# A change to a kernel

A Trainium2 kernel in raw Bass. Each change is traced through the code before it is run; then its result is given, and at the end why.

## The inputs

From the reference program:

~~~python
kernel_name = 'mk_xattn_ffn_d2_seqx_r8_957b13'
~~~

The reference program's inputs, by name, type and shape:

~~~text
x: float32 [4, 256, 256]
ctx_1024: float32 [4, 256, 128]
fside_BxSx2_0: float32 [4, 256, 2]
L0_xattn_Wq: float32 [256, 256]
L0_xattn_Wkv: float32 [128, 512]
L0_xattn_Wout: float32 [256, 256]
L0_xattn_bout: float32 [256]
L0_ffn_router_weight: float32 [16, 256]
L0_ffn_e_bias: float32 [16]
L0_ffn_w_up: float32 [16, 256, 128]
L0_ffn_w_down: float32 [16, 128, 256]
L0_ffn_shared_up: float32 [256, 512]
L0_ffn_shared_down: float32 [512, 256]
L1_xattn_Wq: float32 [256, 256]
L1_xattn_bq: float32 [256]
L1_xattn_Wk: float32 [128, 256]
L1_xattn_bk: float32 [256]
L1_xattn_Wv: float32 [128, 256]
L1_xattn_bv: float32 [256]
L1_xattn_Wkv_dca: float32 [128, 512]
L1_xattn_bkv_dca: float32 [512]
L1_xattn_qn_w: float32 [16]
L1_xattn_qn_b: float32 [16]
L1_xattn_kn_w: float32 [16]
L1_xattn_kn_b: float32 [16]
L1_xattn_kn_dca_w: float32 [16]
L1_xattn_kn_dca_b: float32 [16]
L1_xattn_Wo: float32 [256, 256]
L1_xattn_bo: float32 [256]
L1_ffn_gate_w: float32 [60, 256]
L1_ffn_shared_gate_w: float32 [1, 256]
L1_ffn_w13: float32 [60, 352, 256]
L1_ffn_w2: float32 [60, 256, 176]
L1_ffn_se_gate_up_w: float32 [1408, 256]
L1_ffn_se_down_w: float32 [256, 704]
~~~

## The kernel

This version passes the check below. Parts that the changes do not touch are left out, as marked.

~~~python
from contextlib import ExitStack
import numpy as np
import concourse.bass as bass
from concourse import mybir
from concourse.alu_op_type import AluOpType as ALU
ACT = mybir.ActivationFunctionType
F32 = mybir.dt.float32
BF16 = mybir.dt.bfloat16
U32 = mybir.dt.uint32
AX_X = mybir.AxisListType.X
P = 128
D = 256
KD = D // P
B = 4
S = 256
T = B * S
NT = T // P
QT = S // P
TILES = NT // 2
HT = T // 2
CD = 128
G = 8
# ... lines 23 to 51 left out
class Chain:
    def __init__(self, eng, sem, base=0):
        self.eng, self.sem, self.base, self.n = eng, sem, base, 0
    def link(self, ins):
        self.n += 1
        ins.then_inc(self.sem, 1)
        self.eng.wait_ge(self.sem, self.base + self.n)
class Mem:
# ... lines 60 to 69 left out
    def clear_sems(self, dve):
        for s in self.old_sems:
            dve.sem_clear(s)
        self.old_sems = []
# ... lines 74 to 92 left out
        ins = nc.vector.bn_aggr(m.mv[:, i, :], m.bn[:, i, :])
# ... lines 94 to 104 left out
        ins = nc.vector.bn_aggr(m.mv[:, i, :], m.bn[:, i, :])
# ... lines 106 to 116 left out
        ins = nc.tensor.transpose(m.ps[:, bank, c * P:(c + 1) * P], src[:, c * P:(c + 1) * P], m.ident[:])
# ... lines 118 to 120 left out
        ins = nc.scalar.activation(dst[:, c, i * P:(i + 1) * P], m.ps[:, bank, c * P:(c + 1) * P], ACT.Identity,
                                   bias=bias[:, c:c + 1])
# ... lines 123 to 128 left out
        ins = nc.tensor.matmul(out, xT[:, c, i * P:(i + 1) * P], w[:, c, :], start=(c == 0),
                               stop=(c == KD - 1 and bias is None))
    if bias is not None:
        ins = nc.tensor.matmul(out, ones, bias, start=False, stop=True)
    return ins
SPLITS = [(src, half, th) for src in ("k", "q") for th in range(2) for half in range(KD)]
# ... lines 135 to 141 left out
def split_tensor(nc, pe, m, s, tiles_ready, parts_taken):
    src, half, th = SPLITS[s]
    tile = m.k_tm if src == "k" else m.q_tm
    pe.wait_ge(tiles_ready, (0 if src == "k" else NT) + 4 * th + 4)
# ... lines 146 to 148 left out
        ins = nc.tensor.transpose(m.ps[:, SPLIT_BANKS[s % SB], j * P:(j + 1) * P],
                                  tile[:, 4 * th + j, half * P:(half + 1) * P], m.ident[:])
    return ins
def split_writes(sp, m, stacks, s, part_dma):
    src, half, th = SPLITS[s]
# ... lines 154 to 157 left out
def prep_l0(nc, m, io, block, ctx):
# ... lines 159 to 169 left out
    step, xn_ready, xt_ps, xt_ready = sem("step"), sem("xn_ready"), sem("xt_ps"), sem("xt_ready")
# ... lines 171 to 176 left out
    ps = m.ps
# ... lines 178 to 209 left out
    def _(pe):
# ... lines 211 to 223 left out
        for i in range(NT + 1):
# ... lines 225 to 230 left out
            if i < NT:
# ... lines 232 to 234 left out
                transpose_tile(nc, m, 2 + i % 2, m.xn[:, i, :]).then_inc(xt_ps, 1)
# ... lines 236 to 244 left out
    def _(dve):
# ... lines 246 to 260 left out
        for n in range(2 * NT):
# ... lines 262 to 269 left out
            src = ps[:, (0 if k_side else 4) + i % 2, 0:D].rearrange("p (h a e) -> p h (a e)", h=32, a=4)
            src = src.rearrange("p h (a e) -> p h a e", a=4)
# ... lines 272 to 283 left out
    def _(act):
# ... lines 285 to 292 left out
        for i in range(NT):
# ... lines 294 to 297 left out
            act.wait_ge(xt_ps, i + 1)
# ... lines 299 to 322 left out
def split_scalar(nc, act, m, splits, split_ps, part_dma, hi_ready, rest_ready, mid_ready):
    def high(s):
# ... lines 325 to 327 left out
        nc.scalar.copy(m.part[:, s % SB, 0, :], m.ps[:, SPLIT_BANKS[s % SB], :]).then_inc(hi_ready, 1)
    high(splits[0])
    for s in splits:
# ... lines 331 to 333 left out
        nc.scalar.copy(m.part[:, s % SB, 1, :], m.rest[:, s % SB, :]).then_inc(mid_ready, 1)
# ... lines 335 to 357 left out
def load_side(eng, m, lay, dst, src, loaded, u, b):
    bt, g = u // lay.groups, u % lay.groups
    GT, hd = G // lay.row_tiles, lay.hd
    for k in range(lay.row_tiles):
        row, dims = k * P // 2, (g * G + k * GT) * hd
# ... lines 363 to 372 left out
def load_ones(pool, m, io, lay, ks):
    for b in range(UNIT_BUFS[lay.name]):
        for k in range(lay.row_tiles):
            row = k * P // 2
            pool.dma_start(ks[row + lay.rows:row + lay.krows, b, :, :],
                           io[lay.name + "_ones"][:, 0:G // lay.row_tiles, :]).then_inc(m.ones_ld[lay.name], 16)
def attention(nc, m, lay, io, block, w_dram, b_dram, v_bias=None, late=None):
# ... lines 380 to 382 left out
    ps = m.ps
    CT = 4 // SH
# ... lines 385 to 391 left out
    GT = G // RT
    with ExitStack() as ctx:
# ... lines 394 to 410 left out
        s_ps, s_max, step, neg_ready = sem("s_ps"), sem("s_max"), sem("step"), sem("neg_ready")
        negT_ps, negT_ready, t_ps, t_exp = sem("negT_ps"), sem("negT_ready"), sem("t_ps"), sem("t_exp")
        weighed, sums_copied, tok_ps, tok_used = sem("weighed"), sem("sums_copied"), sem("tok_ps"), sem("tok_used")
        inverted, weighted = sem("inverted"), sem("weighted")
        normalised = weighted if SH == 1 else sem("normalised")
        ow, ob = m.k_tm[:, 0:KD, :], m.k_tm[:, KD, :]
        ow_ld, ob_ld = sem("ow_ld"), sem("ob_ld")
        at_ps, at_ready, out_ps, out_used = (sem(n) for n in ("at_ps", "at_ready", "out_ps", "out_used"))
# ... lines 419 to 451 left out
        def _(pool):
            nc.gpsimd.memset(zero_row, 0.0).then_inc(zero_row_set, 1)
            def normalise(c):
# ... lines 455 to 460 left out
                for q in range(QT):
                    dst = m.attn[:, bt * QT + q, col:col + HG * hd]
                    weight = bcast(rec[:, c % 2, q, :], 2, hd)
                    if SH == 1:
                        out = dst.rearrange("p (k c n e) -> p k c n e", k=2, c=2, n=2)[:, :, c % 2, :, :]
                        src = sums[:, q, :, 0, 0:hd].rearrange("p (k n) e -> p k n e", k=2)
                        weight = weight.rearrange("p (k n) e -> p k n e", k=2)
                    else:
                        out = ctxv[:, c % 2, q, :, :].rearrange("p (n s) e -> p n s e", s=SH)
                        src = sums[:, q, :, :, 0:hd]
                        weight = weight.rearrange("p (n s) e -> p n s e", s=SH)
                    ins = nc.gpsimd.tensor_tensor(out, src, weight, ALU.mult)
                ins.then_inc(weighted, 1)
                if SH == 2:
                    pool.wait_ge(weighted, c + 1)
# ... lines 476 to 484 left out
        def _(pe):
            turned = [0]
            maxed = [0]
            def scores(n, k):
# ... lines 489 to 497 left out
                _, row, col = lay.place(i, k)
                for qt in range(QT):
                    ins = nc.tensor.matmul(ps[:, score_bank(n) + k, qt * S:(qt + 1) * S],
                                           qs[row:row + R, u % NBUF, col, qt * P:(qt + 1) * P],
                                           ks[row:row + R, u % NBUF, col, :], start=True, stop=True)
# ... lines 503 to 516 left out
            def shifted_scores(n):
# ... lines 518 to 523 left out
                for kt in range(QT):
                    for k in range(2):
                        _, row, col = lay.place(i, k)
                        ins = nc.tensor.matmul(ps[:, 2 + 2 * (n % 2) + k, kt * S:(kt + 1) * S],
                                               ks[row:row + lay.krows, b, col, kt * P:(kt + 1) * P],
                                               qs[row:row + lay.krows, b, col, :], start=True, stop=True)
                ins.then_inc(t_ps, 1)
            def values(c):
# ... lines 532 to 534 left out
                for kt in range(QT):
                    for j in range(CT):
                        n, k = CT // 2 * c + j % (CT // 2), j // (CT // 2)
                        head = n // UP % GR * G + lay.place(n % UP, k)[0]
                        row = j * P // CT
                        ins = nc.tensor.matmul(ps[row:row + W, 6, (c % 2) * S:(c % 2 + 1) * S],
# ... lines 541 to 543 left out
            def token_sums(c):
# ... lines 545 to 549 left out
                for q in range(QT):
                    ins = nc.tensor.transpose(ps[:, 7, q * P:(q + 1) * P],
                                              sumsT[:, gi % 2, (c % 2) * S + q * P:(c % 2) * S + (q + 1) * P],
                                              m.ident[:])
# ... lines 554 to 564 left out
            def projected(i):
# ... lines 566 to 570 left out
                matmul_tile(nc, ps[:, out_bank(i) + 1, 0:D], m.xT, i, ow).then_inc(out_ps, 1)
# ... lines 572 to 616 left out
        def _(dve):
            chain = Chain(dve, step)
            def maxima(n):
                u, i = n // UP, n % UP
                for k in range(2):
# ... lines 622 to 624 left out
                    for s, (lo, hi) in enumerate(cuts):
# ... lines 626 to 637 left out
            def inverses(c):
                dve.wait_ge(tok_used, c + 1)
                if c >= 2:
                    dve.wait_ge(weighted, c - 1)
# ... lines 642 to 649 left out
            def added(i):
                bank = NT // 2 + 1 if i == NT - 1 else 1
                dve.wait_ge(out_ps, i + 1)
# ... lines 653 to 688 left out
            m.clear_sems(dve)
# ... lines 690 to 692 left out
        def _(act):
            def maxima_rows(u):
# ... lines 695 to 697 left out
                nc.scalar.copy(negT[:, u % 2, :], ps[0:2 * SH * G, 7, 384:512].bitcast(BF16)
# ... lines 699 to 706 left out
            def copied_sums(gi):
# ... lines 708 to 710 left out
                nc.scalar.copy(sumsT[:, gi % 2, :], ps[:, 6, :]).then_inc(sums_copied, 1)
            def token_copy(c):
                act.wait_ge(tok_ps, c + 1)
                if c >= 2:
                    act.wait_ge(weighted, c - 1)
                nc.scalar.copy(tok[:, c % 2, :, :].rearrange("p q r -> p (q r)"), ps[:, 7, 0:QT * P]
# ... lines 717 to 754 left out
def route_and_experts_l0(nc, m, io):
    with ExitStack() as ctx:
# ... lines 757 to 768 left out
        hot, den = sb("hot", [2, NT, E0]), sb("den", [NT])
        ld, step, root_in, root_out, xn_ready, xt_ps, xt_ready, logit_ps, score_ready = (sem(n) for n in (
            "ld", "step", "root_in", "root_out", "xn_ready", "xt_ps", "xt_ready", "logit_ps", "score_ready"))
        sup, sdown, ysh = sb("sup", [SH0, KD, I0]), sb("sdown", [SH0, D]), sb("ysh", [4, D])
        relu, hid = sb("relu", [2, HT]), sb("hid", [2, HT])
        up_ps, relu_done, hid_done, down_ps, y_copied, added = (sem(n) for n in (
            "up_ps", "relu_done", "hid_done", "down_ps", "y_copied", "added"))
# ... lines 776 to 793 left out
        ps = m.ps
# ... lines 795 to 824 left out
        def _(pe):
            transpose_and_project(nc, pe, m, xn_ready, xt_ps, xt_ready, rw, E0, logit_ps, 6, ld, 64)
# ... lines 827 to 835 left out
            def outputs(n):
                half, e = n // SH0, n % SH0
                pe.wait_ge(hid_done, n + 1)
                for t in range(4):
                    if half and e == 0:
                        pe.wait_ge(y_copied, t + 1)
                    ins = nc.tensor.matmul(ps[:, 2 + t, 0:D], hid[:, n % 2, t * P:(t + 1) * P], sdown[:, e, :],
                                           start=(e == 0), stop=(e == SH0 - 1))
                ins.then_inc(down_ps, 1)
# ... lines 845 to 855 left out
            for n in range(2 * SH0):
                if n + 1 < 2 * SH0:
                    hidden(n + 1)
                outputs(n)
# ... lines 860 to 871 left out
            def routed_outputs(n):
                pe.wait_ge(e_hid_done, n + 1)
                for t in range(4):
                    if n == 0:
                        pe.wait_ge(y_copied, NT)
# ... lines 877 to 901 left out
            def queries(n):
                if n in (20, 21):
# ... lines 904 to 906 left out
                    for t in (2 * p, 2 * p + 1):
                        for c in range(KD):
                            ins = nc.tensor.transpose(ps[:, 6 + p, (t % 2 * KD + c) * P:(t % 2 * KD + c + 1) * P],
                                                      m.xn[:, t, c * P:(c + 1) * P], m.ident[:])
# ... lines 911 to 929 left out
        def _(pool):
# ... lines 931 to 942 left out
            def add_half(half):
                for t in range(4):
                    pool.wait_ge(y_copied, 4 * half + t + 1)
                    i = 4 * half + t
                    nc.gpsimd.tensor_tensor(m.xs[:, i, :], m.xs[:, i, :], ysh[:, t, :], ALU.add).then_inc(added, 1)
            for n in range(2 * SH0):
# ... lines 949 to 951 left out
                nc.gpsimd.tensor_tensor(hid[:, n % 2, :], relu[:, n % 2, :], relu[:, n % 2, :], ALU.mult
                                        ).then_inc(hid_done, 1)
# ... lines 954 to 963 left out
        def _(act):
            layernorm_scalar(nc, act, m, root_in, root_out)
            for i in range(NT):
                act.wait_ge(xt_ps, i + 1)
# ... lines 968 to 971 left out
            def copied_values(i):
                act.wait_ge(v_ps, i + 1)
                for a in range(1 + i % 2):
                    ins = nc.scalar.copy(m.v1[:, i, :, a * (hd + 1):a * (hd + 1) + hd],
                                         ps[:, 7, a * D:(a + 1) * D].rearrange("p (h e) -> p h e", h=H))
                ins.then_inc(v_copied, 1)
            def copy_half(half):
                act.wait_ge(down_ps, SH0 * (half + 1))
                for t in range(4):
                    if half:
                        act.wait_ge(added, t + 1)
                    nc.scalar.copy(ysh[:, t, :], ps[:, 2 + t, 0:D]).then_inc(y_copied, 1)
            for n in range(2 * SH0):
                act.wait_ge(up_ps, n + 1)
                if n >= 2:
                    act.wait_ge(hid_done, n - 1)
# ... lines 988 to 1024 left out
            def queries(n):
# ... lines 1026 to 1029 left out
                if n in (21, 22):
                    p = n - 21
                    act.wait_ge(qh_turned, p + 1)
                    for t in (2 * p, 2 * p + 1):
                        ins = nc.scalar.copy(m.xT[:, :, t * P:(t + 1) * P], ps[:, 6 + p, t % 2 * D:(t % 2 + 1) * D
# ... lines 1035 to 1059 left out
        def _(dve):
            chain = Chain(dve, step)
# ... lines 1062 to 1078 left out
            same_earlier = hot[:, 0, :, :].rearrange("p i (g h) -> p i g h", g=GRP)
# ... lines 1080 to 1083 left out
            link(v.tensor_tensor(hot[:, 0, :, :].rearrange("p i (g h) -> p (i g) h", g=GRP),
                                 biased[:].rearrange("p i (g h) -> p (i g) h", g=GRP),
                                 bcast(gsum[:], 2, GSZ), ALU.mult))
            link(v.tensor_scalar(masked[:], hot[:, 0, :, :], 0.0, None, ALU.add))
            top_indices(nc, link, masked, top8, idx8, idxf)
            for j in range(2):
                ins = v.tensor_tensor(hot[:, j, :, :], bcast(iota[:], 1, NT), bcast(idxf[:, :, j], 2, E0), ALU.is_equal)
            link(ins)
            link(v.tensor_tensor(masked[:], hot[:, 0, :, :], hot[:, 1, :, :], ALU.add))
# ... lines 1093 to 1114 left out
            def keys(n):
# ... lines 1116 to 1144 left out
                if n == 2:
                    m.clear_sems(dve)
# ... lines 1147 to 1199 left out
def transpose_and_project(nc, pe, m, xn_ready, xt_ps, xt_ready, w, n, logit_ps, bank, loaded, count):
    for i in range(NT):
# ... lines 1202 to 1204 left out
        transpose_tile(nc, m, i % 2, m.xn[:, i, :]).then_inc(xt_ps, 1)
# ... lines 1206 to 1208 left out
        ins = matmul_tile(nc, m.ps[:, bank, i * n:(i + 1) * n], m.xT, i, w)
# ... lines 1210 to 1212 left out
        ins = nc.vector.max(top8[:, i, :], values[:, i, :])
    link(ins)
    for i in range(NT):
        ins = nc.vector.max_index(idx8[:, i, :], top8[:, i, :], values[:, i, :])
# ... lines 1217 to 1227 left out
def split1_tensor(nc, pe, m, tile, s, scaled):
    _, half, th = SPLITS[s]
    pe.wait_ge(scaled, th + 1)
    for j in range(4):
        ins = nc.tensor.transpose(m.ps[:, SPLIT1_BANKS[s], j * P:(j + 1) * P],
                                  tile[:, 4 * th + j, half * P:(half + 1) * P], m.ident[:])
# ... lines 1234 to 1236 left out
        ins = nc.scalar.activation(by_batch(m.part[:, s % SB, 0, :])[:, :, lo:hi],
                                   by_batch(m.ps[:, SPLIT1_BANKS[s], :])[:, :, lo:hi], ACT.Identity,
                                   bias=m.norm_T[:, NORM_B[which]:NORM_B[which] + 1],
                                   scale=m.norm_T[:, NORM_W[which]:NORM_W[which] + 1])
# ... lines 1241 to 1243 left out
        ins = nc.vector.scalar_tensor_tensor(by_batch(m.rest[:, s % SB, :])[:, :, lo:hi],
                                             by_batch(m.ps[:, SPLIT1_BANKS[s], :])[:, :, lo:hi],
                                             m.norm_T[:, NORM_W[which]:NORM_W[which] + 1],
                                             by_batch(m.part[:, s % SB, 0, :])[:, :, lo:hi], ALU.mult, ALU.subtract)
# ... lines 1248 to 1250 left out
        ins = nc.scalar.activation(by_batch(m.part[:, s % SB, 1, :])[:, :, lo:hi],
                                   by_batch(m.rest[:, s % SB, :])[:, :, lo:hi], ACT.Identity,
                                   bias=m.norm_T[:, NORM_B[which]:NORM_B[which] + 1])
# ... lines 1254 to 1256 left out
        ins = nc.vector.scalar_tensor_tensor(by_batch(m.part[:, s % SB, 2, :])[:, :, lo:hi],
                                             by_batch(m.rest[:, s % SB, :])[:, :, lo:hi],
                                             m.norm_T[:, NORM_B[which]:NORM_B[which] + 1],
                                             by_batch(m.part[:, s % SB, 1, :])[:, :, lo:hi], ALU.add, ALU.subtract)
# ... lines 1261 to 1267 left out
def load_kv1(sp, m, io, kw, vw, pmask, vb, loaded, small):
    main = P - DCA
    for dst, src in ((kw[:, 0, :], io["L1_wmain"][:, 0:D]), (kw[:, 1, :], io["L1_xattn_Wkv_dca"][:, 0:D]),
# ... lines 1271 to 1274 left out
        sp.dma_start(dst, src).then_inc(loaded, 16)
    for dst, src in ((pmask, "pmask"), (m.norm_T, "L1_norm_T"), (vb, "L1_vb_T")):
        sp.dma_start(dst[:], io[src]).then_inc(small, 16)
class LateQueries:
    def __init__(self, nc, m, ctx):
# ... lines 1280 to 1286 left out
        (self.step, self.root_in, self.root_out, self.xn_ready, self.turned, self.copied, self.q_ps, self.cent) = (
            sem(n) for n in ("step", "root_in", "root_out", "xn_ready", "turned", "copied", "q_ps", "cent"))
# ... lines 1289 to 1292 left out
    def tensor_turned(self, pe, p):
        nc, m = self.nc, self.m
        pe.wait_ge(self.xn_ready, 2 * p + 2)
        for t in (2 * p, 2 * p + 1):
            for c in range(KD):
                ins = nc.tensor.transpose(m.ps[:, 6 + p, (t % 2 * KD + c) * P:(t % 2 * KD + c + 1) * P],
                                          m.xn[:, TILES + t, c * P:(c + 1) * P], m.ident[:])
# ... lines 1300 to 1306 left out
    def tensor_split(self, pe, n):
# ... lines 1308 to 1310 left out
        for j in range(TILES):
            ins = self.nc.tensor.transpose(m.ps[:, 6 + n, j * P:(j + 1) * P],
                                           m.q_tm[:, TILES + j, half * P:(half + 1) * P], m.ident[:])
# ... lines 1314 to 1318 left out
    def scalar_copied(self, act, p):
        m = self.m
        act.wait_ge(self.turned, p + 1)
        for t in (2 * p, 2 * p + 1):
            i = TILES + t
            ins = self.nc.scalar.copy(m.xT[:, :, i * P:(i + 1) * P], m.ps[:, 6 + p, t % 2 * D:(t % 2 + 1) * D].rearrange(
# ... lines 1325 to 1392 left out
E1, I1, TOP1 = 60, 176, 4
I1S = 704
CH = -(-I1S // P)
LAST = I1S - (CH - 1) * P
HC = I1 // 2
HCP = 96
HALF, FULL = 64, 96
BASE = E1 // 4 * 3
ROUND, FURTHER = 8, 3
FIRST = BASE + ROUND
BLOCKS = FIRST + FURTHER * ROUND
OVER = 2 * (BLOCKS - BASE)
MARKS = -(-(T - FULL) // HALF)
SPARE = -(-BLOCKS // TOP1)
EARLY = 12
RING = 24
PAIRS = EARLY // 2
ROWS = TOP1 * T
HALVES = 2
UNITS = HALVES * CH
# ... lines 1413 to 1419 stand in the diff
    return (m.ew13, m.ew2, s) if s < EARLY else (m.ew13b, m.ew2b, s - EARLY)
def ring_loads(q):
    counts = 0
    for p in range(q % (RING // 2), q + 1, RING // 2):
        counts += 32 if 2 * p < E1 else 64
    return counts
def tenants(b):
    if b >= BASE:
        w = E1 + 2 * (b - BASE)
        return ((0, HALF, w), (HALF, HALF, w + 1))
    g, r = divmod(b, 3)
    if r < 2:
        return ((0, HALF, 4 * g + 2 * r), (HALF, HALF, 4 * g + 2 * r + 1))
    return tuple((k * (FULL - HALF), FULL - HALF, 4 * g + k) for k in range(4))
def pair_first(b):
# ... lines 1435 to 1440 stand in the diff
    rest = 3 * P * (e // 4) + 2 * P + (FULL - HALF) * (e % 4) - HALF - whole
    return np.stack([whole, rest, BASE * P - FULL - whole - rest]).astype(np.float32)
def load_weights(eng, m, io, b):
    w13, w2, s = ring_slot(m, b)
    sem = m.ew_loaded[b % RING // 2]
    for w, dram in ((w13, "L1_w13"), (w2, "L1_w2")):
        eng.dma_start(w[:, s:s + 2, :, :].rearrange("p a c n -> p a (c n)"), io[dram][b:b + 2, :, :].rearrange(
            "a p n -> p a n")).then_inc(sem, 16)
def load_further(sp, m, io, b):
    for a in (b, b + 1):
        w13, w2, s = ring_slot(m, a)
# ... lines 1452 to 1456 left out
def further_blocks(nc, link, m, flat, over_f, incl):
    v, iota, own = nc.vector, m.iota, 2 * ROUND
# ... lines 1459 to 1466 left out
def fetch_rows(nc, m, b):
    nc.gpsimd.indirect_dma_start(m.xg[:, b % XBUF, :], None, m.x_rows, bass.IndirectOffsetOnAxis(m.token[:, b:b + 1], 0)
                                 ).then_inc(m.x_loaded[b % XBUF], 16)
def route_shared_l1(nc, m, io, block, ctx):
# ... lines 1471 to 1479 left out
    hot = sb("hot", [TOP1, NT, E1])
# ... lines 1481 to 1487 left out
    at_low, at_blk = sb("at_low", [2, TOP1, P]), sb("at_blk", [2, TOP1, 2 * BLOCKS])
    blk_flat = at_blk[:].rearrange("p a j n -> p (a j n)")
    many = blk_flat[:, 0:E1 * MARKS].rearrange("p (e n) -> p e n", e=E1)
    row_f, empty = at_low[:, 0, 0, 0:BLOCKS], sb("empty", [BLOCKS])
    over_f = sb("over_f", [1 + OVER])
    hid, lin = sb("hid", [HBUF, TILES * P]), sb("lin", [2, TILES * P])
    zeros_bf = sb("zeros_bf", [2 * D], BF16, parts=1)
    ysh = m.xg[:, FETCH:FETCH + YSH, :]
    zero_row = ysh[0:SPARE, 0, :]
    ld, step, root_in, root_out, xn_ready, xt_ps, xt_ready, logit_ps, logit_ready, exp_in, exp_out = (
        sem(n) for n in ("ld", "step", "root_in", "root_out", "xn_ready", "xt_ps", "xt_ready", "logit_ps",
                         "logit_ready", "exp_in", "exp_out"))
    mask_ready, rank_ps, gate_ready, slot_ready, blk_ready, table_ps, row_ready = (sem(n) for n in (
        "mask_ready", "rank_ps", "gate_ready", "slot_ready", "blk_ready", "table_ps", "row_ready"))
    gu_ps, silu_done, hid_done, y_ps, y_copied, added, zero_set, zero_sent = (sem(n) for n in (
        "gu_ps", "silu_done", "hid_done", "y_ps", "y_copied", "added", "zero_set", "zero_sent"))
# ... lines 1504 to 1509 stand in the diff
    m.flat = [t[:].rearrange("p a b c -> p (a b c)") for t in (hot, at_low, at_blk)]
    ps = m.ps
    @block.sync
    def _(sp):
        sp.dma_start(gw[:], io["L1_gates_T"].rearrange("(c p) n -> p c n", p=P)).then_inc(ld, 16)
        sp.dma_start(m.iota[:], io["iota"].partition_broadcast(P)).then_inc(ld, 16)
        sp.dma_start(upper[:], io["upper"]).then_inc(ld, 16)
        sp.dma_start(dest[:], io["dest"]).then_inc(ld, 16)
        sp.dma_start(empty[:], io["empty"].partition_broadcast(P)).then_inc(ld, 16)
        sp.dma_start(starts[:], io["starts"].partition_broadcast(P)).then_inc(ld, 16)
        for c in range(CH):
# ... lines 1521 to 1523 left out
            if c == 1:
                sp.dma_start(sw2[:, 0:CH - 1, :], io["L1_shared_w2"][0:(CH - 1) * P, :].rearrange(
                    "(c p) n -> p c n", p=P)).then_inc(sw2_loaded, 16)
                sp.dma_start(sw2[0:LAST, CH - 1, :], io["L1_shared_w2"][(CH - 1) * P:I1S, :]
# ... lines 1528 to 1535 left out
    def _(pe):
        def gate_up(q):
            h, c = q // CH, q % CH
            if h == 0:
                pe.wait_ge(sw_loaded[c], 16)
            if q >= 2:
                pe.wait_ge(silu_done, q - 1)
            for a in range(2 if c < CH - 1 else 1):
                if a == 1 and q in TABLE_INSIDE:
                    table(TABLE_INSIDE[q])
                own = slice((2 * c + a) * P, (2 * c + a + 1) * P)
                for k in range(KD):
                    ins = nc.tensor.matmul(ps[:, 2 * (q % 2) + a, :], sw13[:, k, own],
                                           m.xT[:, k, h * TILES * P:(h + 1) * TILES * P],
                                           start=(k == 0), stop=(k == KD - 1))
            ins.then_inc(gu_ps, 1)
        def outputs(q):
            h, c = q // CH, q % CH
            rows = P if c < CH - 1 else LAST
            pe.wait_ge(hid_done, q + 1)
            if q == 0:
                pe.wait_ge(sw2_loaded, 32)
            for t in range(TILES):
                if c == 0 and h > 0:
                    pe.wait_ge(y_copied, (h - 1) * TILES + t // 2 * 2 + 2)
                if c == 0 and t % 2 == 0:
                    nc.tensor.matmul(ps[:, 4 + t // 2, :], zeros_bf[:, 0:P], zeros_bf[:], start=True, stop=False)
                nc.tensor.matmul(ps[:, 4 + t // 2, (t % 2) * D:(t % 2 + 1) * D],
                                 hid[0:rows, q % HBUF, t * P:(t + 1) * P], sw2[0:rows, c, :],
                                 start=False, stop=(c == CH - 1 and t % 2 == 1)).then_inc(y_ps, 1)
# ... lines 1566 to 1575 left out
        def table(i):
            pe.wait_ge(blk_ready, i + 1)
            for j in range(TOP1):
                ins = nc.tensor.matmul(ps[:, 6, 0:2 * BLOCKS], at_low[:, i % 2, j, :], at_blk[:, i % 2, j, :],
                                       start=(i == 0 and j == 0), stop=(i == NT - 1 and j == TOP1 - 1))
            ins.then_inc(table_ps, 1)
        for i in range(NT):
# ... lines 1583 to 1585 left out
            transpose_tile(nc, m, 4 + i % 2, m.xn[:, i, :]).then_inc(xt_ps, 1)
# ... lines 1587 to 1591 left out
        gate_up(0)
        gate_up(1)
        for q in range(UNITS):
            if q + 2 < UNITS:
                gate_up(q + 2)
            if q + 2 in TABLE_BEHIND:
                table(TABLE_BEHIND[q + 2])
            if q < UNITS - 1:
                outputs(q)
# ... lines 1601 to 1604 left out
        m.last_outputs = lambda: outputs(UNITS - 1)
    @block.scalar
    def _(act):
        def silu(q):
            b, last = 2 * (q % 2), q % CH == CH - 1
            rows, up = (slice(0, LAST), ps[LAST:2 * LAST, b, :]) if last else (slice(0, P), ps[:, b + 1, :])
            act.wait_ge(gu_ps, q + 1)
            if q >= 2:
                act.wait_ge(hid_done, q - 1)
            if q >= HBUF:
                act.wait_ge(y_ps, TILES * (q - HBUF + 1))
            nc.scalar.activation(hid[rows, q % HBUF, :], ps[rows, b, :], ACT.Silu)
            nc.scalar.copy(lin[rows, q % 2, :], up).then_inc(silu_done, 1)
        def shared_tile(i):
            act.wait_ge(y_ps, TILES * (CH * (i // TILES + 1) - 1) + i % TILES // 2 * 2 + 2)
# ... lines 1620 to 1624 left out
            nc.scalar.activation(ysh[:, i % YSH, :], ps[:, 4 + i % TILES // 2, i % 2 * D:(i % 2 + 1) * D], ACT.Identity,
                                 scale=m.gate[:, i:i + 1]).then_inc(y_copied, 1)
        layernorm_scalar(nc, act, m, root_in, root_out)
        for i in range(NT):
            act.wait_ge(xt_ps, i + 1)
# ... lines 1630 to 1633 left out
        nc.scalar.activation(hot[:, 1, :, :], hot[:, 0, :, :], ACT.Exp).then_inc(exp_out, 1)
        silu(0)
        silu(1)
        for q in range(2, UNITS):
            silu(q)
# ... lines 1639 to 1646 left out
    def _(pool):
        def multiply(q):
            rows = slice(0, P if q % CH < CH - 1 else LAST)
            pool.wait_ge(silu_done, q + 1)
            nc.gpsimd.tensor_tensor(hid[rows, q % HBUF, :], hid[rows, q % HBUF, :], lin[rows, q % 2, :], ALU.mult
                                    ).then_inc(hid_done, 1)
        def add_tile(i):
            pool.wait_ge(y_copied, i + 1)
            nc.gpsimd.tensor_tensor(m.xs[:, i, :], m.xs[:, i, :], ysh[:, i % YSH, :], ALU.add).then_inc(added, 1)
        nc.gpsimd.memset(zero_row, 0.0).then_inc(zero_set, 1)
        for q in range(UNITS):
            multiply(q)
# ... lines 1659 to 1670 left out
    def _(dve):
        chain = Chain(dve, step)
# ... lines 1673 to 1685 left out
        v.tensor_tensor(hot[:, 0, :, :], lg, bcast(top[:], 2, E1), ALU.subtract).then_inc(exp_in, 1)
        dve.wait_ge(exp_out, 1)
        link(v.tensor_reduce(total[:], hot[:, 1, :, :], AX_X, ALU.add))
        link(v.reciprocal(top[:], total[:]))
        link(v.tensor_tensor(prob[:], hot[:, 1, :, :], bcast(top[:], 2, E1), ALU.mult))
        top_indices(nc, link, prob, topw, idx8, idxf)
        for j in range(TOP1):
            ins = v.tensor_tensor(hot[:, j, :, :], bcast(iota[:, 0:E1], 1, NT), bcast(idxf[:, :, j], 2, E1),
                                  ALU.is_equal)
        link(ins)
        v.tensor_tensor(slot_of, hot[:, 0, :, :], hot[:, 1, :, :], ALU.add)
        link(v.tensor_tensor(prob[:], hot[:, 2, :, :], hot[:, 3, :, :], ALU.add))
# ... lines 1698 to 1701 left out
        link(v.tensor_tensor(many, bcast(count[:], 2, MARKS), bcast(marks[:], 1, E1), ALU.is_gt))
        link(v.tensor_reduce(extra[:], many, AX_X, ALU.add))
# ... lines 1704 to 1712 left out
        link(v.tensor_tensor(hot[:], hot[:], bcast(slot_of, 1, TOP1), ALU.mult))
        link(v.tensor_reduce(picked[:], hot[:], AX_X, ALU.add))
# ... lines 1715 to 1720 left out
        for i in range(NT):
            if i >= 2:
                dve.wait_ge(table_ps, i - 1)
            v.tensor_tensor(at_low[:, i % 2, :, :], bcast(iota[:], 1, TOP1), bcast(low[:, :, i], 2, P), ALU.is_equal)
            for j in range(TOP1):
                for a, val in enumerate((value[:, j, i:i + 1], topw[:, i, j:j + 1])):
                    ins = v.tensor_scalar(at_blk[:, i % 2, j, a * BLOCKS:(a + 1) * BLOCKS], iota[:, 0:BLOCKS],
                                          blk[:, j, i:i + 1], val, ALU.is_equal, ALU.mult)
            ins.then_inc(blk_ready, 1)
        dve.wait_ge(table_ps, NT)
        link(v.tensor_tensor(row_f, ps[:, 6, 0:BLOCKS], empty[:], ALU.add))
        link(v.tensor_copy(m.row[:], row_f))
        v.tensor_scalar(m.token[:], m.row[:], 2, None, ALU.logical_shift_right).then_inc(row_ready, 1)
        v.tensor_copy(m.row_w[:], ps[:, 6, BLOCKS:2 * BLOCKS]).then_inc(m.table_read, 1)
        further_blocks(nc, link, m, blk_flat, over_f, incl)
def routed_l1(nc, m, io, block, ctx, out):
    def sem(n):
# ... lines 1738 to 1747 stand in the diff
    y_settled = sem("y_settled")
    settled_mark = act_g[0:1, 0, 0:1]
# ... lines 1750 to 1773 stand in the diff
        def load(b, end):
            q = pair_first(b)
            if q is not None and q >= RING // 2:
                sp.wait_ge(y_ps, pair_last(q - RING // 2) + 1)
                if 2 * q < E1:
# ... lines 1779 to 1785 stand in the diff
            if b >= XBUF:
                pool.wait_ge(xt_ps, b - XBUF + 1)
            fetch_rows(nc, m, b)
        def send(b):
            pool.wait_ge(y_done, b + 1)
            nc.gpsimd.indirect_dma_start(m.y_rows, bass.IndirectOffsetOnAxis(m.row[:, b:b + 1], 0),
                                         yb[:, b % YBUF, :], None).then_inc(y_sent[b % YBUF], 16)
        def step(b, end):
            if b + FETCH < end:
                fetch(b + FETCH)
            send(b)
            if b == end - 1:
# ... lines 1798 to 1912 stand in the diff
        return m.sem("cs_" + n)
    fetched = [sem(f"fetched{i}") for i in range(NT)]
    step, total = sem("step"), sem("total")
    tiles = m.y_rows[0:ROWS, :].rearrange("(i p j) d -> i p j d", p=P, j=TOP1)
    out_tiles = out.rearrange("b (i p) d -> (b i) p d", p=P)
    @block.sync
    def _(sp):
        sp.wait_ge(y_settled, 1)
        for i in range(0, NT, 2):
            sp.dma_start(yt[i], tiles[i]).then_inc(fetched[i], 16)
        for i in range(NT):
# ... lines 1924 to 1932 left out
    def _(dve):
        link = Chain(dve, step).link
# ... lines 1935 to 1939 left out
def build(nc, io, out):
    with ExitStack() as ctx:
# ... lines 1942 to 1948 left out
        m.ident = m.sb("ident", [P, P])
# ... lines 1950 to 1953 left out
        m.ew13 = m.sb("ew13", [P, EARLY, KD, 2 * I1])
# ... lines 1955 to 1960 left out
        m.row, m.row_w = m.sb("row", [P, BLOCKS], U32), m.sb("row_w", [P, BLOCKS])
# ... lines 1962 to 1964 left out
        m.ps = ctx.enter_context(nc.psum_tensor("ps", [P, 8, 512], F32))
# ... lines 1966 to 1999 left out
        with ExitStack() as scope:
            m.ew13b = m.sb("ew13b", [P, RING - EARLY, KD, 2 * I1], ctx=scope)
            m.ew2b = m.sb("ew2b", [HCP, RING - EARLY, 2, D], ctx=scope)
            m.iota = m.sb("iota", [P, P], ctx=scope)
            m.xg = m.sb("xg", [P, XBUF, D], ctx=scope)
            m.x_loaded = [m.sem(f"x_loaded{j}") for j in range(XBUF)]
# ... lines 2006 to 2012 left out
def host_layout(inputs):
    io = {n: np.ascontiguousarray(a) for n, a in inputs.items()}
    io["ctxT"] = np.ascontiguousarray(np.asarray(io.pop("ctx_1024")).reshape(T, CD).T)
    io["ident"] = np.eye(P, dtype=np.float32)
# ... lines 2017 to 2037 left out
    io["L1_gates_T"] = np.concatenate([io.pop("L1_ffn_gate_w"), io.pop("L1_ffn_shared_gate_w")]).T.copy()
    gate_up, down = io.pop("L1_ffn_se_gate_up_w"), io.pop("L1_ffn_se_down_w")
    cuts = [slice(a * I1S + c * P, a * I1S + min((c + 1) * P, I1S)) for c in range(CH) for a in range(2)]
    io["L1_shared_w13"] = np.concatenate([gate_up[own] for own in cuts]).T.copy()
    io["L1_shared_w2"] = down.T.copy()
    io["L1_w13"] = rows_together(io.pop("L1_ffn_w13").transpose(0, 2, 1), P)
    io["L1_w2"] = np.pad(rows_together(io.pop("L1_ffn_w2").transpose(0, 2, 1), HC), ((0, 0), (0, HCP - HC), (0, 0)))
# ... lines 2045 to 2061 left out
~~~

## The check

Each version is built for the chip and then run in the instruction-level simulator with its race detector on. The run must end, and the outputs must be finite and agree with the reference within bounds. A version can fail by a data race, a semaphore race, a deadlock, NaN or inf, wrong values, a read of memory that it has not written, or a refusal by the build. The simulator fills memory that was never written with NaN and refuses most reads of bytes that still belong to an earlier tile. The race detector takes semaphore waits and drains, with what follows from them, as order. Queue order serves between TensorE's matmuls and transposes, except in the row-tile case below; on another engine it does not order a compute instruction's write after an earlier compute instruction's read, whatever the distance. It also counts as data races, when nothing orders them, two engines on one PSUM bank and 32-partition quadrant, reads included; two matmuls from different row tiles of one tiling mode into one bank and quadrant; and two Pool instructions in which different Q7 cores both read or both write the same 16 partitions, the cores being counted from each operand's start partition. A wait on an engine's compute instruction covers its earlier compute instructions. Most reads of SBUF or PSUM bytes last written under another tensor's name are refused, padding included.

## Change 1, to the kernel above

~~~diff
--- before.py
+++ after.py
@@ -1413,7 +1413,9 @@
 MASK_UNIT = 0
 TABLE_INSIDE, TABLE_BEHIND, TABLE_AFTER = {6: 0, 7: 2, 8: 5}, {7: 3, 8: 6}, {4: 1, 5: 4, 6: 7}
 HBUF, YSH = 3, 3
-XBUF, YBUF, FETCH = 11, 4, 8
+XBUF, YBUF, FETCH = 11, 6, 8
+GROUPS_ROUND = -(-ROUND // 3)
+FIRST_GROUPS = BASE // 3 + GROUPS_ROUND
 FETCH_UNIT, FETCH_AT = UNITS - 4, (0, 2, 4, 6, FETCH)
 def ring_slot(m, b):
     s = b % RING
@@ -1435,6 +1437,21 @@
     return None if b < BASE and b % 3 == 2 else tenants(b)[0][2] // 2
 def pair_last(q):
     return 3 * (q // 2) + 2 if 2 * q < E1 else BASE + q - E1 // 2
+def group_blocks(g):
+    if g < BASE // 3:
+        return range(3 * g, 3 * g + 3)
+    r, k = divmod(g - BASE // 3, GROUPS_ROUND)
+    first = BASE + r * ROUND
+    return range(first + 3 * k, min(first + 3 * k + 3, first + ROUND))
+def spot(b):
+    k = b if b < BASE else (b - BASE) % ROUND
+    return k % 3
+def parted(blocks):
+    return [p for p in (blocks[0:2], blocks[2:3]) if len(p)]
+def halves(b):
+    whole, k = (0, b) if b < BASE else divmod(b - BASE, ROUND)
+    done = 2 * (b // 3) if b < BASE else 2 * (BASE // 3) + whole * (2 * (ROUND // 3) + (ROUND % 3 > 0)) + 2 * (k // 3)
+    return done + (1 if spot(b) < 2 else 2)
 def slot_starts():
     e = np.arange(E1)
     whole = 3 * P * (e // 4) + HALF * (e % 4)
@@ -1504,6 +1521,7 @@
     sw_loaded = [sem(f"sw_loaded{c}") for c in range(CH)]
     sw2_loaded = sem("sw2_loaded")
     sw13, sw2 = sb("sw13", [KD, 2 * I1S]), sb("sw2", [CH, D])
+    m.sw2 = sw2
     m.over_ready, m.shared_read, m.y_copied, m.added = sem("over_ready"), silu_done, y_copied, added
     m.table_read = sem("table_read")
     m.token = empty[:].bitcast(U32)
@@ -1738,10 +1756,10 @@
         return m.sem("f2_" + n, ctx)
     xg, x_loaded = m.xg, m.x_loaded
     hot, at_low, at_blk = m.flat
-    xgT = at_low.rearrange("p (j d) -> p j d", j=4)
-    act_g, hid = (hot[:, a * 2 * I1:(a + 1) * 2 * I1].rearrange("p (j n) -> p j n", j=2) for a in range(2))
-    hidT = hot[0:HC, 4 * I1:4 * I1 + 4 * P].rearrange("p (j n) -> p j n", j=2)
-    yb = at_blk[:, 0:YBUF * D].rearrange("p (j d) -> p j d", j=YBUF)
+    xgT = at_low[:, 0:3 * D].rearrange("p (j d) -> p j d", j=3)
+    act_g, hid = (hot[:, a * 3 * I1:(a + 1) * 3 * I1].rearrange("p (j n) -> p j n", j=3) for a in range(2))
+    hidT = hot[0:HC, 6 * I1:6 * I1 + 6 * P].rearrange("p (j n) -> p j n", j=3)
+    yb = m.sw2
     y_sent = [sem(f"y_sent{j}") for j in range(YBUF)]
     xt_ps, xt_done, gu_ps, silu_done, hid_done, ht_ps, ht_done, y_ps, y_done = (sem(n) for n in (
         "xt_ps", "xt_done", "gu_ps", "silu_done", "hid_done", "ht_ps", "ht_done", "y_ps", "y_done"))
@@ -1750,24 +1768,27 @@
     flat = m.ew13b[:].rearrange("p s c n -> p (s c n)")
     yt = [flat[:, i * TOP1 * D:(i + 1) * TOP1 * D].rearrange("p (j d) -> p j d", j=TOP1) for i in range(NT)]
     ps = m.ps
-    def all_rounds(eng, ahead, step):
-        for b in range(FIRST - ahead):
-            step(b, FIRST)
+    x_ps = (ps[:, 6, 0:D], ps[:, 6, D:2 * D], ps[:, 7, 0:D])
+    hid_ps = (ps[0:HC, 3, 0:D], ps[0:HC, 3, D:2 * D], ps[0:HC, 5, 0:D])
+    out_ps = (ps[:, 4, 0:D], ps[:, 4, D:2 * D], ps[:, 7, 0:D])
+    def all_rounds(eng, first, size, ahead, step):
+        for n in range(first - ahead):
+            step(n, first)
         eng.wait_ge(m.over_ready, 1)
         units = eng.value_load(m.over[0:1, 0:1], min_val=0, max_val=OVER)
         def further(r):
-            end = FIRST + r * ROUND
+            end = first + r * size
             if r == FURTHER:
-                for b in range(end - ahead, end):
-                    step(b, end)
+                for n in range(end - ahead, end):
+                    step(n, end)
                 return
             with eng.If(units > 2 * (r + 1) * ROUND):
-                for b in range(end - ahead, end + ROUND - ahead):
-                    step(b, end + ROUND)
+                for n in range(end - ahead, end + size - ahead):
+                    step(n, end + size)
                 further(r + 1)
             with eng.Else():
-                for b in range(end - ahead, end):
-                    step(b, end)
+                for n in range(end - ahead, end):
+                    step(n, end)
         further(0)
     @block.sync
     def _(sp):
@@ -1779,7 +1800,7 @@
                     load_weights(sp, m, io, 2 * q)
                 else:
                     load_further(sp, m, io, 2 * q)
-        all_rounds(sp, ROUND, load)
+        all_rounds(sp, FIRST, ROUND, ROUND, load)
     @block.gpsimd
     def _(pool):
         def fetch(b):
@@ -1798,115 +1819,133 @@
                 for a in range(end - YBUF, end):
                     pool.wait_ge(y_sent[a % YBUF], 16 * (a // YBUF + 1))
         pool.wait_ge(m.added, NT)
-        all_rounds(pool, FETCH, step)
+        all_rounds(pool, FIRST, ROUND, FETCH, step)
         nc.gpsimd.memset(settled_mark, 0.0).then_inc(y_settled, 1)
     @block.tensor
     def _(pe):
-        def turn_x(b):
+        def turn_x(b, sent):
             pe.wait_ge(x_loaded[b % XBUF], 16 * (b // XBUF + 1))
-            if b >= 2:
-                pe.wait_ge(xt_done, b - 1)
+            if spot(b) == 2 and sent:
+                pe.wait_ge(y_done, sent)
             for c in range(KD):
-                ins = nc.tensor.transpose(ps[:, 6 + b % 2, c * P:(c + 1) * P], xg[:, b % XBUF, c * P:(c + 1) * P],
+                ins = nc.tensor.transpose(x_ps[spot(b)][:, c * P:(c + 1) * P], xg[:, b % XBUF, c * P:(c + 1) * P],
                                           m.ident[:])
             ins.then_inc(xt_ps, 1)
         def gate_up(b):
             q = pair_first(b)
             if q is not None:
                 pe.wait_ge(m.ew_loaded[q % (RING // 2)], ring_loads(q))
-            pe.wait_ge(xt_done, b + 1)
-            if b >= 2:
-                pe.wait_ge(hid_done, b - 1)
+            pe.wait_ge(xt_done, halves(b))
             for c in range(KD):
                 for row, n, w in tenants(b):
                     w13, _, s = ring_slot(m, w)
-                    ins = nc.tensor.matmul(ps[row:row + n, b % 2, 0:2 * I1], xgT[:, b % 4, c * P + row:c * P + row + n],
+                    ins = nc.tensor.matmul(ps[row:row + n, spot(b), 0:2 * I1],
+                                           xgT[:, spot(b), c * P + row:c * P + row + n],
                                            w13[:, s, c, :], start=(c == 0), stop=(c == KD - 1))
             ins.then_inc(gu_ps, 1)
         def turn_hid(b):
-            pe.wait_ge(hid_done, b + 1)
-            if b >= 2:
-                pe.wait_ge(ht_done, b - 1)
+            pe.wait_ge(hid_done, halves(b))
+            if b == 2:
+                pe.wait_ge(m.y_copied, NT)
             for c in range(2):
-                ins = nc.tensor.transpose(ps[0:HC, 2 + b % 2, c * P:(c + 1) * P],
-                                          hid[:, b % 2, c * HC:(c + 1) * HC], m.ident[:])
+                ins = nc.tensor.transpose(hid_ps[spot(b)][:, c * P:(c + 1) * P],
+                                          hid[:, spot(b), c * HC:(c + 1) * HC], m.ident[:])
             ins.then_inc(ht_ps, 1)
         def outputs(b):
-            pe.wait_ge(ht_done, b + 1)
-            if b == 0:
-                pe.wait_ge(m.y_copied, NT)
-            if b >= 2:
-                pe.wait_ge(y_done, b - 1)
+            pe.wait_ge(ht_done, halves(b))
+            if b >= 3:
+                pe.wait_ge(y_done, b - spot(b))
             for c in range(2):
                 for row, n, w in tenants(b):
                     _, w2, s = ring_slot(m, w)
-                    ins = nc.tensor.matmul(ps[row:row + n, 4 + b % 2, 0:D], hidT[:, b % 2, c * P + row:c * P + row + n],
+                    ins = nc.tensor.matmul(out_ps[spot(b)][row:row + n, :], hidT[:, spot(b), c * P + row:c * P + row + n],
                                            w2[0:HC, s, c, :], start=(c == 0), stop=(c == 1))
             ins.then_inc(y_ps, 1)
-        def step(b, end):
-            if b + 3 < end:
-                turn_x(b + 3)
-            if b + 2 < end:
-                gate_up(b + 2)
-            if b + 1 < end:
-                turn_hid(b + 1)
-            outputs(b)
+        def step(g, end):
+            ahead = group_blocks(g + 1) if g + 1 < end else ()
+            for b in ahead:
+                turn_x(b, group_blocks(g)[0])
+            for b in group_blocks(g):
+                turn_hid(b)
+            for many in (2, 4):
+                for b in ahead:
+                    if len(tenants(b)) == many:
+                        gate_up(b)
+                for b in group_blocks(g):
+                    if len(tenants(b)) == many:
+                        outputs(b)
         pe.wait_ge(m.table_read, 1)
-        for b in range(3):
-            turn_x(b)
+        for b in group_blocks(0):
+            turn_x(b, 0)
         m.last_outputs()
         pe.wait_ge(m.shared_read, UNITS)
-        gate_up(0)
-        gate_up(1)
-        turn_hid(0)
-        all_rounds(pe, 3, step)
+        for b in group_blocks(0):
+            gate_up(b)
+        all_rounds(pe, FIRST_GROUPS, GROUPS_ROUND, 1, step)
     @block.scalar
     def _(act):
-        def copy_x(b):
-            act.wait_ge(xt_ps, b + 1)
-            if b >= 4:
-                act.wait_ge(gu_ps, b - 3)
-            nc.scalar.copy(xgT[:, b % 4, :], ps[:, 6 + b % 2, 0:D]).then_inc(xt_done, 1)
-        def silu(b):
-            act.wait_ge(gu_ps, b + 1)
-            if b >= 2:
-                act.wait_ge(hid_done, b - 1)
-            nc.scalar.activation(act_g[:, b % 2, :], ps[:, b % 2, 0:I1], ACT.Silu).then_inc(silu_done, 1)
-        def step(b, end):
-            act.wait_ge(ht_ps, b + 1)
-            if b >= 2:
-                act.wait_ge(y_ps, b - 1)
-            nc.scalar.copy(hidT[:, b % 2, :], ps[0:HC, 2 + b % 2, 0:2 * P]).then_inc(ht_done, 1)
-            if b + 3 < end:
-                copy_x(b + 3)
-            if b + 2 < end:
-                silu(b + 2)
-        for b in range(3):
-            copy_x(b)
+        def copy_x(bs):
+            p, n = spot(bs[0]), len(bs)
+            act.wait_ge(xt_ps, bs[-1] + 1)
+            if bs[0] >= 3:
+                act.wait_ge(gu_ps, bs[0] - p)
+            nc.scalar.copy(xgT[:, p:p + n, :].rearrange("p j d -> p (j d)"), ps[:, 6 + p // 2, 0:n * D]
+                           ).then_inc(xt_done, 1)
+        def copy_hid(bs):
+            p, n = spot(bs[0]), len(bs)
+            act.wait_ge(ht_ps, bs[-1] + 1)
+            if bs[0] >= 3:
+                act.wait_ge(y_ps, bs[0] - p)
+            src = ps[0:HC, 3, 0:2 * D] if p == 0 else hid_ps[p]
+            nc.scalar.copy(hidT[:, p:p + n, :].rearrange("p j d -> p (j d)"), src).then_inc(ht_done, 1)
+        def silu(bs):
+            p, n = spot(bs[0]), len(bs)
+            act.wait_ge(gu_ps, bs[-1] + 1)
+            if bs[0] >= 3:
+                act.wait_ge(hid_done, halves(bs[0] - p - 1))
+            nc.scalar.activation(act_g[:, p:p + n, :], ps[:, p:p + n, 0:I1], ACT.Silu).then_inc(silu_done, 1)
+        def step(g, end):
+            ahead = group_blocks(g + 1) if g + 1 < end else ()
+            for bs in parted(ahead):
+                copy_x(bs)
+            for bs in parted(group_blocks(g)):
+                copy_hid(bs)
+            for bs in parted(ahead):
+                silu(bs)
+        for bs in parted(group_blocks(0)):
+            copy_x(bs)
         m.last_copies()
-        silu(0)
-        silu(1)
-        all_rounds(act, 3, step)
+        for bs in parted(group_blocks(0)):
+            silu(bs)
+        all_rounds(act, FIRST_GROUPS, GROUPS_ROUND, 1, step)
     @block.vector
     def _(dve):
-        def multiply(b):
-            dve.wait_ge(silu_done, b + 1)
-            if b >= 2:
-                dve.wait_ge(ht_ps, b - 1)
-            nc.vector.tensor_tensor(hid[:, b % 2, :], act_g[:, b % 2, :], ps[:, b % 2, I1:2 * I1], ALU.mult
+        def multiply(bs):
+            p, n = spot(bs[0]), len(bs)
+            dve.wait_ge(silu_done, halves(bs[0]))
+            if bs[0] >= 3:
+                dve.wait_ge(ht_ps, bs[0] - p)
+            nc.vector.tensor_tensor(hid[:, p:p + n, :], act_g[:, p:p + n, :], ps[:, p:p + n, I1:2 * I1], ALU.mult
                                     ).then_inc(hid_done, 1)
-        m.clear_sems(dve)
-        def step(b, end):
-            if b + 2 < end:
-                multiply(b + 2)
-            dve.wait_ge(y_ps, b + 1)
+        def weighted(b, last):
+            dve.wait_ge(y_ps, last + 1)
             if b >= YBUF:
                 dve.wait_ge(y_sent[b % YBUF], 16 * (b // YBUF))
-            nc.vector.tensor_scalar(yb[:, b % YBUF, :], ps[:, 4 + b % 2, 0:D], m.row_w[:, b:b + 1], None,
+            nc.vector.tensor_scalar(yb[:, b % YBUF, :], out_ps[spot(b)], m.row_w[:, b:b + 1], None,
                                     ALU.mult).then_inc(y_done, 1)
-        multiply(0)
-        multiply(1)
-        all_rounds(dve, 2, step)
+        m.clear_sems(dve)
+        def step(g, end):
+            ahead = parted(group_blocks(g + 1) if g + 1 < end else ())
+            for k, bs in enumerate(parted(group_blocks(g))):
+                if k < len(ahead):
+                    multiply(ahead[k])
+                for b in bs:
+                    weighted(b, bs[-1])
+            for bs in ahead[len(parted(group_blocks(g))):]:
+                multiply(bs)
+        for bs in parted(group_blocks(0)):
+            multiply(bs)
+        all_rounds(dve, FIRST_GROUPS, GROUPS_ROUND, 1, step)
     combine_and_store(nc, m, block, yt, y_settled, out)
 def combine_and_store(nc, m, block, yt, y_settled, out):
     def sem(n):
~~~

### Trace

1. The hunks, in order.
 - Constants: YBUF 4 to 6, with new GROUPS_ROUND and FIRST_GROUPS.
 - Helpers: `group_blocks`, `spot`, `parted`, `halves`.
 - `m.sw2 = sw2`.
 - Views: xgT three slots of at_low; act_g, hid and hidT three slots of hot; yb on sw2; six y_sent semaphores.
 - PSUM: x_ps in banks 6, 6, 7; hid_ps in 3, 3, 5; out_ps in 4, 4, 7; gate_up in banks 0 to 2. `all_rounds` takes sizes.
 - SP and Pool calls take the new arguments.
 - PE, ACT and DVE work by groups of three; xt_done, silu_done, hid_done and ht_done now count parts.

2. Constants. BASE = 45, ROUND = 8, FIRST = 53, BLOCKS = 77, CH = 6, UNITS = 12. GROUPS_ROUND = 3 and FIRST_GROUPS = 15 + 3 = 18. `group_blocks(14)` = 42..44, (15) = 45..47, (17) = 51..52, (18) = 53..55, (20) = 59..60, (26) = 75..76. Spots for 45..52 are 0,1,2,0,1,2,0,1, and 53 is 0 again.
 `halves`: 0,1→1; 2→2; 3→3; 44→30; 45→31; 47→32; 50→34; 51,52→35; 53→30+5+1 = 36. A two-block group gives one part, so 35 then 36 is right. The counts match the increments.

3. View sizes. hot has 4·8·60 = 1920 floats; act_g and hid take 2·528 = 1056, and hidT ends at 1056+768 = 1824. at_low has 1024, and xgT uses 768. sw2 is [P, 6, 256], and YBUF = 6 fits exactly. No new SBUF tensor appears. Two semaphores are added; the total cannot be formed.

4. yb on sw2. Does a DVE write reach sw2 while the last shared matmuls read it? `outputs(UNITS - 1)` runs in `m.last_outputs()`, before `gate_up(0)`. `weighted(0, 1)` has `dve.wait_ge(y_ps, last + 1)`, on later PE instructions, so the earlier matmuls are covered. The sw2 loads are behind PE's `sw2_loaded` wait. Send reads 128 rows of a slot: `weighted` writes all 128, because the tenants cover 64+64 or 4·32 rows. The name of the bytes is the same tensor's.
 Slot reuse: `weighted(6)` waits y_sent[0] ≥ 16, block 52 waits y_sent[4] ≥ 128 (b=4..46 gives eight sends). The final loop `range(end - YBUF, end)` covers six slots.

5. hot and at_low reuse. ACT's first `copy_x` follows xt_ps, whose PE transposes follow `pe.wait_ge(m.table_read, 1)`. That is incremented on the last DVE read of the table, after the DVE uses of hot, and PE's own table reads of at_low come before it in the wait chain (`dve.wait_ge(table_ps, NT)`). `silu` and `copy_hid` come later still. `further_blocks` gets only blk_flat, which yb no longer uses.

6. Bank 6. PE writes spots 0 and 1, and ACT reads 512 columns after `act.wait_ge(xt_ps, bs[-1] + 1)`, so both halves are finished. Can PE turn the next group under that read? Step g turns group g+1; the `gate_up` of group g stood in step g-1, each with `pe.wait_ge(xt_done, halves(b))`. For g=17, `gate_up(52)` waited 35. Closed. The transposes do not accumulate, so a flag clear over the bank costs nothing. The first use follows table_read, the last DVE read of bank 6.

7. Bank 7, shared by x_ps[2] and out_ps[2] among three engines.
 - turn_x spot 2 against the DVE read: block 8 in step 1 has sent = 3, so y_done ≥ 3 covers `weighted(2)`. Block 55 in step 17 has sent = 51, which covers block 50. In step 0, sent = 0 skips the wait for block 5; out_ps[2] has no reader yet, and `copy_x` of block 2 was closed by `gate_up(2)`.
 - outputs spot 2 against ACT's `copy_x` of the next group: in step 0, `many` = 2 does gate_up(3), gate_up(4), outputs(0), outputs(1); `many` = 4 does gate_up(5), which waits xt_done ≥ 4, then outputs(2). In step 14, gate_up(45..47) comes in the first pass and outputs(44) in the second. From 15 on, every ahead gate_up precedes every output. In step 16 the ahead group has no spot 2, and block 50's own copy was waited for in step 15. Closed.
 - DVE read against ACT read: y_ps of block 2 follows that xt_done wait on PE, and the next `copy_x` follows y_done. Both directions are ordered.
 - No transpose stands between the two c matmuls of one output, so no clear breaks the sum. The Trainium skill's PSUM page says `first_mm` clears a whole bank in its quadrants; here each block's group is finished before another starts in bank 7 or 4.

8. Bank 4. outputs(0) and outputs(1) both write it; DVE's `weighted(0, 1)` waits y_ps ≥ 2, so it never reads under outputs(1). outputs(3) has y_done ≥ 3 - 0 = 3, and outputs(4) the same. The shared readers of banks 4 and 5 are closed by `pe.wait_ge(m.y_copied, NT)` in `turn_hid(2)`, which precedes outputs(0) and is also ahead of the first write to bank 5.

9. Banks 3 and 5. ACT reads bank 3 after ht_ps ≥ 2, so both spots are written. turn_hid of the next group follows `pe.wait_ge(ht_done, halves(b))` in outputs of this one. Before routed work, bank 3 is released by `pe.wait_ge(m.shared_read, UNITS)`. Shapes: `ps[0:HC, 3, 0:2 * D]` is [88, 512] into two hidT slots, also 512. Closed.

10. Banks 0 to 2. PE fills spots 0 and 1; ACT's `silu` waits for both; DVE's multiply waits silu_done, so ACT and DVE do not read these banks together. The next gate_up follows turn_hid's hid_done wait for every block of the group. One PSUM input and one SBUF input in the multiply are legal.

11. SBUF slots. copy_x waits gu_ps ≥ bs[0]-p: block 5 gives 3, block 55 gives 53. copy_hid waits y_ps the same way. silu waits hid_done ≥ halves(bs[0]-p-1): block 53 gives halves(52) = 35. multiply waits ht_ps. All cover the whole previous group.

12. Can the groups hang? PE step g needs y_done of groups up to g-1. DVE step g-1 issues multiply(g, part 1), weighted(g-1, part 1), multiply(g, part 2), weighted(g-1, part 2); these need silu of group g, which needs gu_ps from PE step g-1, already issued. ACT step g-1 issues copy_x(g), copy_hid(g-1), silu(g); copy_x(g) needs turn_x(g), which needs y_done only of groups up to g-2. No cycle.
 Uneven group 17: step 17 multiplies 53,54, weighs 51,52, then the trailing loop multiplies 55. In step 16 only one multiply is paired. Fine.
 Pool: block 3g+5 is fetched in Pool step 3g-3, behind send(3g-4), in group g-2. weighted(b) needs send(b-6), behind fetch(b+2), which waits xt_ps ≥ b-8. Weights: block 55 is pair 40, reloaded after y_ps ≥ 45. turn_hid(2)'s y_copied needs ACT's `m.last_copies()`, which precedes silu and needs outputs PE has already issued; its body is left out.

13. Conditional rounds. PE, ACT and DVE take 17 steps then branch on `units > 2 * (r + 1) * ROUND`; Pool takes 45 and SP 45, with the same condition. With the first branch taken, PE runs 17..19 with end 21 and Pool 45..52 with end 61, ending consistently at block 60. `parted(())` gives an empty list.

14. Forecast. The riskiest new access is outputs of spot 2 into bank 7 beside ACT's copy of x_ps[2], closed by `pe.wait_ge(xt_done, halves(b))` in the gate_up issued before it. Every changed access closes on a printed wait; what remains is the unseen semaphore total and the left-out lines. The version is expected to pass.

Verdict before the run: it passes the check (chance of passing: 85 in 100).

### Result

The version passed the check. It also gave the right result on a Trainium2 chip.

## Why change 1 passed

A near version failed with a data race:

~~~text
PsumBankConflict: PSUM bank conflict (core 0): Activation READ(ps) and the earlier PE WRITE(ps) both use PSUM bank 7, partitions 0-31, and nothing orders them: the earlier instruction is PE instruction #2072 and engine Activation is only synchronized with PE instructions through #2066.
Prior Instruction I-10427 :  PE Matmult out=[dt.float32@ps_set+3968:[[4096, 88], [1, 128]]] in=[dt.float32@ident_set:[[128, 128], [1, 128]], dt.float32@r1_hot_set+968:[[1920, 128], [1, 88]]] start_tensor_calc=True stop_tensor_calc=True is_transpose=True tile_size=(128, 128) tile_position=(0, 0)  update:S[f2_ht_ps]++1
[cut]
~~~

From that version to this one (the hunks that bear on the fault; 5 others are left out):

~~~diff
--- before.py
+++ after.py
@@ -1770,6 +1770,6 @@
     ps = m.ps
     x_ps = (ps[:, 6, 0:D], ps[:, 6, D:2 * D], ps[:, 7, 0:D])
-    hid_ps = (ps[0:HC, 3, 0:D], ps[0:HC, 3, D:2 * D], ps[0:HC, 7, D:2 * D])
-    out_ps = (ps[:, 4, 0:D], ps[:, 4, D:2 * D], ps[:, 5, 0:D])
+    hid_ps = (ps[0:HC, 3, 0:D], ps[0:HC, 3, D:2 * D], ps[0:HC, 5, 0:D])
+    out_ps = (ps[:, 4, 0:D], ps[:, 4, D:2 * D], ps[:, 7, 0:D])
     def all_rounds(eng, first, size, ahead, step):
         for n in range(first - ahead):
@@ -1824,6 +1824,8 @@
     @block.tensor
     def _(pe):
-        def turn_x(b):
+        def turn_x(b, sent):
             pe.wait_ge(x_loaded[b % XBUF], 16 * (b // XBUF + 1))
+            if spot(b) == 2 and sent:
+                pe.wait_ge(y_done, sent)
             for c in range(KD):
                 ins = nc.tensor.transpose(x_ps[spot(b)][:, c * P:(c + 1) * P], xg[:, b % XBUF, c * P:(c + 1) * P],
@@ -1863,5 +1865,5 @@
             ahead = group_blocks(g + 1) if g + 1 < end else ()
             for b in ahead:
-                turn_x(b)
+                turn_x(b, group_blocks(g)[0])
             for b in group_blocks(g):
                 turn_hid(b)
~~~

The riskiest place is bank 7. PE writes `x_ps[2]` and `out_ps[2]` there, ACT copies the first out and DVE reads the second. `outputs` of a spot-2 block is issued after `gate_up` of the next group's spot-2 block, where there is one. That `gate_up` holds `pe.wait_ge(xt_done, halves(b))`, so ACT's copy is over. In the other direction `pe.wait_ge(y_done, sent)` holds a spot-2 `turn_x` until DVE has read the output of the group two before the one being turned.

The near version put `hid_ps[2]` into bank 7: `ps[0:HC, 7, D:2 * D]`. Its `turn_hid` came straight after `turn_x` of the next group; as printed for the passing version, `turn_hid` waits only for `hid_done` and, at block 2, `m.y_copied`, and neither covers ACT's copy of the next group's `x_ps[2]`. The message's output offset 3968 is bank 7, column 384. Its input offset 968 is slot 2 of `hid`, second half. So PE #2072 is the second transpose of a spot-2 `turn_hid`. The ACT read is likely `copy_x` of the next spot-2 block, ordered only through #2066, which would be the last `turn_x` transpose if the six that follow are the three `turn_hid` calls.

The rule, from the check and the PSUM page: two engines may not use one bank and quadrant unordered, even at different columns. Moving `hid_ps[2]` to bank 5 takes away that write; `out_ps[2]`, now in bank 7, stands behind the `xt_done` wait.

The trace in hindsight. Step 7 decided it: it took bank 7 pair by pair, found gate_up(5) with xt_done ≥ 4 ahead of outputs(2), and checked the change from four to two tenants at step 14 and the short group at 17. Its sent values 3 and 51 recount correctly.

Step 3 left the semaphore total open and step 12 left the body of `m.last_copies()` open; the pass settles both for this build and run.

To carry over. When work is regrouped so that two PSUM uses share a bank, check every pair of engines on that bank in issue order, disjoint columns included, and find the wait that proves the other engine's read has ended before the next write.
